# A change to a kernel

A Trainium2 kernel in raw Bass. Each change is traced through the code before it is run; then its result is given, and at the end why.

## The inputs

The reference program's inputs, by name, type and shape:

~~~text
dense_ctx: float32 [2048, 16]
ids: int32 [2048, 32]
tbl_0: float32 [12500, 64]
tbl_1: float32 [1000, 64]
tbl_2: float32 [12500, 64]
tbl_3: float32 [1250, 64]
tbl_4: float32 [1250, 64]
tbl_5: float32 [12500, 64]
tbl_6: float32 [12500, 64]
tbl_7: float32 [12500, 64]
tbl_8: float32 [1250, 64]
tbl_9: float32 [1000, 64]
tbl_10: float32 [12500, 64]
tbl_11: float32 [12500, 64]
tbl_12: float32 [1000, 64]
tbl_13: float32 [1250, 64]
tbl_14: float32 [125000, 64]
tbl_15: float32 [12500, 64]
tbl_16: float32 [12500, 64]
tbl_17: float32 [1250, 64]
tbl_18: float32 [12500, 64]
tbl_19: float32 [1250, 64]
tbl_20: float32 [1000, 64]
tbl_21: float32 [125000, 64]
tbl_22: float32 [1000, 64]
tbl_23: float32 [12500, 64]
tbl_24: float32 [1250, 64]
tbl_25: float32 [1000, 64]
tbl_26: float32 [12500, 64]
tbl_27: float32 [1000, 64]
tbl_28: float32 [1250, 64]
tbl_29: float32 [12500, 64]
tbl_30: float32 [12500, 64]
tbl_31: float32 [12500, 64]
W_top1: float32 [272, 512]
b_top1: float32 [512]
W_top2: float32 [512, 256]
b_top2: float32 [256]
W_top3: float32 [256, 1]
L0_rec_kernel: float32 [64, 496, 64]
L0_rec_W: float32 [256, 496]
L0_rec_b: float32 [256]
~~~

## The kernel

This version passes the check below.

~~~python
from contextlib import ExitStack
import concourse.bass as bass
from concourse import mybir
NUM_FIELDS = 32
EMB = 64
BATCH = 2048
DENSE = 16
D1 = 256
H1 = 512
H2 = 256
P = 128
COLS = 512
DOUBLES = NUM_FIELDS // 2
CHUNK_TILES = (1, 3, 4, 4, 4)
CHUNKS = [(sum(CHUNK_TILES[:i]), tiles) for i, tiles in enumerate(CHUNK_TILES)]
NCHUNKS = len(CHUNKS)
assert sum(CHUNK_TILES) * P == BATCH
SLOTS = []
for _m in range(1, DOUBLES):
    SLOTS += [(_m, _j) for _j in range(_m)]
    if _m % 4 == 3:
        SLOTS += [(_m - 2, None), (_m, None)]
NSLOTS = len(SLOTS)
FIRST_SLOT = {m: SLOTS.index((m, 0)) for m in range(1, DOUBLES)}
SLOT_BLOCK = []
BLOCKS = []
for _m, _j in SLOTS:
    SLOT_BLOCK.append(len(BLOCKS))
    BLOCKS += [(_m, None, 0)] if _j is None else [(_m, _j, 0), (_m, _j, 1)]
NBLOCKS = len(BLOCKS)
NQUADS = NBLOCKS // 4
assert NBLOCKS == 248
GROUP_QUADS = 32
HALVES = 2
QUARTER = 32
NGROUPS = -(-NQUADS // GROUP_QUADS)
PHASE = 2
NPHASES = NSLOTS // PHASE
TURN_EVERY = 2
RING = 3
SUM_LAG = 2
PROD_BLOCKS = 16
PROD_QUADS = PROD_BLOCKS // 4
TURNS_AHEAD = 4
SPARE_AT = NQUADS - (NGROUPS - 1) * GROUP_QUADS
SPARE = 32 - SPARE_AT
assert HALVES * 4 * SPARE == DENSE
NSUMS = NGROUPS * HALVES
LAYER_TERMS = [NSUMS] * 4 + [4] * 2 + [2]
NOUTS = len(LAYER_TERMS)
H1_OUTS, H2_OUTS = 4, 6
FIRST_LAYER_PHASE = 4
K_PIECES = [(1, 3), (4, 5), (6, 7), (8, 9), (10, 11), (12, 13), (14, 14), (15, 15)]
def row_slots(m):
    return [s for s, (row, j) in enumerate(SLOTS) if row == m and j is not None]
def piece_range(piece):
    first, last = K_PIECES[piece]
    start = FIRST_SLOT[first]
    end = FIRST_SLOT[last + 1] if last + 1 < DOUBLES else NSLOTS
    return start, end
def piece_of(s):
    return next(n for n in range(len(K_PIECES)) if piece_range(n)[0] <= s < piece_range(n)[1])
def last_slot_of_double(j):
    return max(s for s, (m, p) in enumerate(SLOTS) if j in (m, p) or (p is None and j == m - 1))
LAST_SLOT = [last_slot_of_double(j) for j in range(DOUBLES)]
def pair_index(r, c):
    return r * NUM_FIELDS - r * (r + 1) // 2 + c - r - 1
def block_pairs(n):
    m, j, half = BLOCKS[n]
    if j is None:
        return (2 * m, 2 * m + 1), (2 * m - 2, 2 * m - 1)
    return (2 * j, 2 * m + half), (2 * j + 1, 2 * m + half)
def sum_rows():
    rows = [0] * (NSUMS * P)
    for n in range(NBLOCKS):
        quad = n // 4
        for half, pair in enumerate(block_pairs(n)):
            rows[(quad // GROUP_QUADS * HALVES + half) * P + n % 4 * 32 + quad % GROUP_QUADS] = pair_index(*pair)
    return rows
def quads_done(phase):
    if phase < 0:
        return 0
    if phase >= NPHASES - 1:
        return NQUADS
    return SLOT_BLOCK[(phase + 1) * PHASE] // 4
def program():
    steps = [("fold", 0, 0)]
    steps += [("turn", 0, j) for j in range(TURNS_AHEAD)]
    for i in range(NCHUNKS):
        for phase in range(NPHASES):
            steps += [("slot", i, s) for s in range(phase * PHASE, (phase + 1) * PHASE)]
            if i == 0:
                turned = [j for j in range(TURNS_AHEAD, DOUBLES) if FIRST_SLOT[j] // PHASE - 1 == phase]
            else:
                turn = TURNS_AHEAD + phase // TURN_EVERY
                turned = [turn] if phase % TURN_EVERY == TURN_EVERY - 1 and turn < DOUBLES else []
            steps += [("turn", i, j) for j in turned]
            turn = (phase - NPHASES) // TURN_EVERY + TURNS_AHEAD
            if i + 1 < NCHUNKS and phase % TURN_EVERY == TURN_EVERY - 1 and turn >= 0:
                steps.append(("turn", i + 1, turn))
            if phase < SUM_LAG and i > 0:
                late = range(quads_done(NPHASES - 1 + phase - SUM_LAG), quads_done(NPHASES + phase - SUM_LAG))
                steps += [("sum", i - 1, q) for q in late]
            done = range(quads_done(phase - SUM_LAG - 1), quads_done(phase - SUM_LAG))
            steps += [("sum", i, q) for q in done]
            k = (phase - FIRST_LAYER_PHASE) // TURN_EVERY
            if i > 0 and phase % TURN_EVERY == TURN_EVERY - 1 and 0 <= k < NOUTS:
                steps.append(("layer", i - 1, k))
    steps += [("sum", NCHUNKS - 1, q) for q in range(quads_done(NPHASES - 1 - SUM_LAG), NQUADS)]
    steps += [("layer", NCHUNKS - 1, k) for k in range(NOUTS)]
    return steps
PROGRAM = program()
RING_USES = [step for step in PROGRAM if step[0] in ("slot", "turn", "layer")]
RING_USE = {step: n for n, step in enumerate(RING_USES)}
TURN_USE = {step[1:]: n for n, step in enumerate(step for step in PROGRAM if step[0] == "turn")}
def ring_bank(kind, i, which):
    return 2 * (RING_USE[kind, i, which] % RING)
def wait(engine, semaphore, count):
    if count > 0:
        engine.wait_ge(semaphore, count)
def build(nc, tables, ids, dense_t, k_slots, w_cols, l0_b, w_top1, b_top1, w_top2, b_top2, w_top3, out):
    fp32 = mybir.dt.float32
    i32 = mybir.dt.int32
    u32 = mybir.dt.uint32
    ALU = mybir.AluOpType
    ACT = mybir.ActivationFunctionType
    with ExitStack() as ctx:
        def sb(name, shape, dt=fp32):
            return ctx.enter_context(nc.sbuf_tensor(name, shape, dt))
        def psum(name, shape):
            return ctx.enter_context(nc.psum_tensor(name, shape, fp32))
        def sem(name):
            return ctx.enter_context(nc.semaphore(name))
        k_sb = sb("k_sb", [P, NSLOTS, P])
        emb = sb("emb", [P, DOUBLES, 4, 2, EMB])
        emb_t = sb("emb_t", [P, DOUBLES, COLS])
        prod = sb("prod", [P, PROD_BLOCKS, COLS])
        ids_sb = sb("ids_sb", [P, BATCH // P, NUM_FIELDS], i32)
        ident = sb("ident", [P, P])
        row_sel = sb("row_sel", [P, 63])
        w_comb_sb = sb("w_comb_sb", [P, NSUMS, H1])
        b_comb_sb = sb("b_comb_sb", [P, H1 // P])
        w2_sb = sb("w2_sb", [P, H1 // P, H2])
        w3_sb = sb("w3_sb", [P, H2 // P])
        l0_b_sb = sb("l0_b_sb", [P, D1 // P])
        b1_sb = sb("b1_sb", [P, H1 // P])
        b2_sb = sb("b2_sb", [P, H2 // P])
        sums_sb = sb("sums_sb", [P, NSUMS, COLS])
        h1_sb = sb("h1_sb", [P, H1 // P, COLS])
        h2_sb = sb("h2_sb", [P, H2 // P, COLS])
        y_sb = sb("y_sb", [1, BATCH])
        w_cols_sb, w1_sb = h1_sb[:, 0:D1 // P, :], h1_sb[:, D1 // P:, :]
        bilinear = psum("bilinear", [P, 2 * RING, COLS])
        sums = psum("sums", [P, HALVES, COLS])
        s_ids = [sem(f"s_ids{n}") for n in range(2)]
        s_k = [sem(f"s_k{n}") for n in range(len(K_PIECES))]
        s_factors = sem("s_factors")
        s_weights = sem("s_weights")
        s_consts = sem("s_consts")
        s_ident = sem("s_ident")
        s_folded = sem("s_folded")
        s_folded_out = sem("s_folded_out")
        s_gathered = [sem(f"s_gathered{j}") for j in range(DOUBLES)]
        s_turned = sem("s_turned")
        s_emb_t = sem("s_emb_t")
        s_bilinear = sem("s_bilinear")
        s_prod = sem("s_prod")
        s_summed = sem("s_summed")
        s_sums_out = sem("s_sums_out")
        s_dense = sem("s_dense")
        s_layer = sem("s_layer")
        s_layer_out = sem("s_layer_out")
        s_stored = sem("s_stored")
        def cols(i):
            return CHUNKS[i][1] * P
        def gathered_count(i):
            return 32 * (CHUNKS[i][0] + CHUNKS[i][1])
        block = ctx.enter_context(nc.Block())
        @block.sync
        def _(sp):
            ids_by_tile = ids.rearrange("(t p) f -> p t f", p=P)
            first = CHUNK_TILES[0]
            sp.dma_start(ids_sb[:, 0:first, :], ids_by_tile[:, 0:first, :]).then_inc(s_ids[0], 16)
            for piece in range(len(K_PIECES)):
                start, end = piece_range(piece)
                sp.dma_start(k_sb[:, start:end, :], k_slots[:, start:end, :]).then_inc(s_k[piece], 16)
                if piece == 0:
                    sp.dma_start(ids_sb[:, first:, :], ids_by_tile[:, first:, :]).then_inc(s_ids[1], 16)
            for i in range(NCHUNKS):
                at = CHUNKS[i][0] * P
                sp.wait_ge(s_sums_out, (i + 1) * NSUMS)
                for b in range(8):
                    row = 32 * (b % 4) + SPARE_AT
                    sp.dma_start(sums_sb[row:row + SPARE, NSUMS - HALVES + b // 4, 0:cols(i)],
                                 dense_t[b * SPARE:(b + 1) * SPARE, at:at + cols(i)]).then_inc(s_dense, 16)
            sp.wait_ge(s_layer_out, NCHUNKS * NOUTS)
            sp.dma_start(out, y_sb[:]).then_inc(s_stored, 16)
            sp.wait_ge(s_stored, 16)
        @block.gpsimd
        def _(pool):
            pool.wait_ge(s_ids[0], 16)
            for i, (start, tiles) in enumerate(CHUNKS):
                if i == 1:
                    pool.wait_ge(s_consts, 1)
                    pool.wait_ge(s_ids[1], 16)
                for j in range(DOUBLES):
                    if i > 0:
                        pool.wait_ge(s_turned, TURN_USE[i - 1, j] + 1)
                    for f in (2 * j, 2 * j + 1):
                        for t in range(tiles):
                            nc.gpsimd.indirect_dma_start(
                                emb[:, j, t, f % 2, :], None, tables[f],
                                bass.IndirectOffsetOnAxis(ap=ids_sb[:, start + t, f:f + 1].bitcast(u32), axis=0),
                            ).then_inc(s_gathered[j], 16)
                    if i == 0 and j == 0:
                        pool.wait_ge(s_consts, 1)
                        nc.gpsimd.affine_select(out=ident[:], in_=ident[:], compare_op=ALU.not_equal, fill=1.0,
                                                base=0, pattern=[[-1, P]], channel_multiplier=1).then_inc(s_ident, 1)
        @block.scalar
        def _(act):
            factors = (
                (w_cols_sb, w_cols.rearrange("(k p) n -> p k n", p=P)),
                (w1_sb, w_top1[0:D1, :].rearrange("(k p) n -> p k n", p=P)),
                (l0_b_sb[:], l0_b),
                (b1_sb[:], b_top1),
            )
            for dst, src in factors:
                act.dma_start(dst, src).then_inc(s_factors, 16)
            weights = [
                (w2_sb[:], w_top2.rearrange("(g p) n -> p g n", p=P)),
                (w3_sb[:], w_top3),
                (b2_sb[:], b_top2),
            ]
            for b in range(8):
                row = 32 * (b % 4) + SPARE_AT
                weights.append((w_comb_sb[row:row + SPARE, NSUMS - HALVES + b // 4, :],
                                w_top1[D1 + b * SPARE:D1 + (b + 1) * SPARE, :]))
            for dst, src in weights:
                act.dma_start(dst, src).then_inc(s_weights, 16)
            def turn_out(i, j):
                act.wait_ge(s_turned, TURN_USE[i, j] + 1)
                if i > 0:
                    act.wait_ge(s_prod, (i - 1) * NSLOTS + LAST_SLOT[j] + 1)
                nc.scalar.activation(emb_t[:, j, 0:cols(i)], bilinear[:, ring_bank("turn", i, j), 0:cols(i)],
                                     ACT.Copy).then_inc(s_emb_t, 1)
            def group_out(i, g):
                act.wait_ge(s_summed, i * NQUADS + min(GROUP_QUADS * (g + 1), NQUADS))
                wait(act, s_layer, (i - 1) * NOUTS + H1_OUTS)
                for half in range(HALVES):
                    nc.scalar.activation(sums_sb[:, g * HALVES + half, 0:cols(i)], sums[:, half, 0:cols(i)],
                                         ACT.Copy).then_inc(s_sums_out, 1)
            def layer_out(i, k):
                n = cols(i)
                source = bilinear[:, ring_bank("layer", i, k), 0:n]
                act.wait_ge(s_layer, i * NOUTS + k + 1)
                if k < H1_OUTS:
                    nc.scalar.activation(h1_sb[:, k, 0:n], source, ACT.Relu,
                                         bias=b_comb_sb[:, k:k + 1]).then_inc(s_layer_out, 1)
                elif k < H2_OUTS:
                    m = k - H1_OUTS
                    nc.scalar.activation(h2_sb[:, m, 0:n], source, ACT.Relu,
                                         bias=b2_sb[:, m:m + 1]).then_inc(s_layer_out, 1)
                else:
                    at = CHUNKS[i][0] * P
                    nc.scalar.activation(y_sb[:, at:at + n], source[0:1, :], ACT.Copy).then_inc(s_layer_out, 1)
            for kind, i, which in PROGRAM:
                if kind == "turn":
                    turn_out(i, which)
                elif kind == "sum" and ((which + 1) % GROUP_QUADS == 0 or which == NQUADS - 1):
                    group_out(i, which // GROUP_QUADS)
                elif kind == "layer":
                    layer_out(i, which)
        @block.vector
        def _(dve):
            nc.vector.memset(ident[:], 0.0).then_inc(s_consts, 1)
            nc.vector.memset(row_sel[:], 0.0).then_inc(s_consts, 1)
            dve.wait_ge(s_consts, 2)
            nc.vector.memset(row_sel[:, 31:32], 1.0).then_inc(s_consts, 1)
            dve.wait_ge(s_factors, 16 * 4)
            dve.wait_ge(s_folded, 1)
            nc.vector.tensor_tensor(b_comb_sb[:], bilinear[:, NSUMS, 0:H1 // P], b1_sb[:], ALU.add).then_inc(s_folded_out, 1)
            for at, g in enumerate(reversed(range(NSUMS))):
                dve.wait_ge(s_folded, at + 2)
                if g >= NSUMS - HALVES:
                    parts_out = [slice(32 * b, 32 * b + SPARE_AT) for b in range(4)]
                else:
                    parts_out = [slice(0, P)]
                for rows in parts_out:
                    last = nc.vector.tensor_copy(w_comb_sb[rows, g, :], bilinear[rows, g, :])
                last.then_inc(s_folded_out, 1)
            def multiply(i, s):
                m, j = SLOTS[s]
                n = cols(i)
                g = i * NSLOTS + s
                bank = ring_bank("slot", i, s)
                quad = i * NQUADS + SLOT_BLOCK[s] // 4
                at = (i * NBLOCKS + SLOT_BLOCK[s]) % PROD_BLOCKS
                wait(dve, s_summed, quad - PROD_QUADS + 1)
                dve.wait_ge(s_bilinear, g + 1)
                if j is None:
                    nc.vector.tensor_tensor(prod[EMB:P, at, 0:n], bilinear[EMB:P, bank, 0:n],
                                            emb_t[EMB:P, m - 1, 0:n], ALU.mult)
                    last = nc.vector.tensor_tensor(prod[0:EMB, at, 0:n], bilinear[0:EMB, bank + 1, 0:n],
                                                   emb_t[0:EMB, m, 0:n], ALU.mult)
                else:
                    last = nc.vector.tensor_tensor(prod[:, at:at + 2, 0:n], bilinear[:, bank:bank + 2, 0:n],
                                                   emb_t[:, j:j + 1, 0:n].to_broadcast([P, 2, n]), ALU.mult)
                last.then_inc(s_prod, 1)
            for kind, i, which in PROGRAM:
                if kind == "slot":
                    multiply(i, which)
        @block.tensor
        def _(pe):
            def fold():
                pe.wait_ge(s_factors, 16 * 4)
                for m in range(H1 // P):
                    for k in range(D1 // P):
                        last = nc.tensor.matmul(bilinear[:, NSUMS, m:m + 1], w1_sb[:, k, m * P:(m + 1) * P],
                                                l0_b_sb[:, k:k + 1], start=k == 0, stop=k == D1 // P - 1)
                last.then_inc(s_folded, 1)
                for g in reversed(range(NSUMS)):
                    for k in range(D1 // P):
                        last = nc.tensor.matmul(bilinear[:, g, :], w_cols_sb[:, k, g * P:(g + 1) * P], w1_sb[:, k, :],
                                                start=k == 0, stop=k == D1 // P - 1)
                    last.then_inc(s_folded, 1)
                pe.wait_ge(s_consts, 3)
                pe.wait_ge(s_ident, 1)
                pe.wait_ge(s_folded_out, 1 + NSUMS)
            def ring_free(kind, i, which):
                use = RING_USE[kind, i, which] - RING
                if use < 0:
                    return
                kind, i, which = RING_USES[use]
                if kind == "slot":
                    pe.wait_ge(s_prod, i * NSLOTS + which + 1)
                elif kind == "turn":
                    pe.wait_ge(s_emb_t, TURN_USE[i, which] + 1)
                else:
                    pe.wait_ge(s_layer_out, i * NOUTS + which + 1)
            def turn(i, j):
                ring_free("turn", i, j)
                pe.wait_ge(s_gathered[j], gathered_count(i))
                for t in range(CHUNKS[i][1]):
                    last = nc.tensor.transpose(bilinear[:, ring_bank("turn", i, j), t * P:(t + 1) * P],
                                               emb[:, j, t, :, :], ident[:])
                last.then_inc(s_turned, 1)
            def slot(i, s):
                m, j = SLOTS[s]
                n = cols(i)
                bank = ring_bank("slot", i, s)
                if i == 0 and (s == 0 or piece_of(s) != piece_of(s - 1)):
                    pe.wait_ge(s_k[piece_of(s)], 16)
                if j == 0:
                    pe.wait_ge(s_emb_t, TURN_USE[i, m] + 1)
                ring_free("slot", i, s)
                low = m if j is not None else m - 1
                for row, double in ((0, low), (EMB, m)):
                    for col in range(0, P, QUARTER):
                        last = nc.tensor.matmul(bilinear[col:col + QUARTER, bank + row // EMB, 0:n],
                                                k_sb[row:row + EMB, s, col:col + QUARTER],
                                                emb_t[row:row + EMB, double, 0:n], start=True, stop=True,
                                                tile_position=(row, col))
                last.then_inc(s_bilinear, 1)
            def slot_of_block(n):
                return max(s for s in range(NSLOTS) if SLOT_BLOCK[s] <= n)
            def sum_quad(i, quad):
                n = cols(i)
                group, pos = divmod(quad, GROUP_QUADS)
                if pos == 0:
                    wait(pe, s_sums_out, i * NSUMS + group * HALVES)
                pe.wait_ge(s_prod, i * NSLOTS + slot_of_block(4 * quad + 3) + 1)
                at = (i * NBLOCKS + 4 * quad) % PROD_BLOCKS
                for half in range(HALVES):
                    rows = slice(half * EMB, (half + 1) * EMB)
                    for b in range(4):
                        last = nc.tensor.matmul(sums[32 * b:32 * b + 32, half, 0:n], row_sel[rows, 31 - pos:63 - pos],
                                                prod[rows, at + b, 0:n], start=pos == 0,
                                                stop=pos == GROUP_QUADS - 1 or quad == NQUADS - 1,
                                                tile_position=(half * EMB, 32 * b))
                last.then_inc(s_summed, 1)
            def layer(i, k):
                n = cols(i)
                if i == 0 and k == 0:
                    pe.wait_ge(s_weights, 16 * 11)
                ring_free("layer", i, k)
                if k < H1_OUTS:
                    pe.wait_ge(s_sums_out, (i + 1) * NSUMS)
                elif k < H2_OUTS:
                    pe.wait_ge(s_layer_out, i * NOUTS + H1_OUTS)
                else:
                    pe.wait_ge(s_layer_out, i * NOUTS + H2_OUTS)
                for term in range(LAYER_TERMS[k]):
                    if k < H1_OUTS:
                        if term == NSUMS - HALVES:
                            pe.wait_ge(s_dense, (i + 1) * (16 * 8))
                        weights, x = w_comb_sb[:, term, k * P:(k + 1) * P], sums_sb[:, term, 0:n]
                    elif k < H2_OUTS:
                        weights, x = w2_sb[:, term, (k - H1_OUTS) * P:(k - H1_OUTS + 1) * P], h1_sb[:, term, 0:n]
                    else:
                        weights, x = w3_sb[:, term:term + 1], h2_sb[:, term, 0:n]
                    last = nc.tensor.matmul(bilinear[0:weights.shape[1], ring_bank("layer", i, k), 0:n], weights, x,
                                            start=term == 0, stop=term == LAYER_TERMS[k] - 1)
                last.then_inc(s_layer, 1)
            for kind, i, which in PROGRAM:
                if kind == "fold":
                    fold()
                elif kind == "turn":
                    turn(i, which)
                elif kind == "slot":
                    slot(i, which)
                elif kind == "sum":
                    sum_quad(i, which)
                elif kind == "layer":
                    layer(i, which)
def kernel(**inputs):
    import numpy as np
    import concourse.bacc as bacc
    from concourse.bass_utils import run_bass_kernel_spmd
    nc = bacc.Bacc("TRN2", target_bir_lowering=False, num_devices=1)
    arrays = {}
    def give(name, a):
        a = np.ascontiguousarray(a)
        arrays[name] = a
        return nc.dram_tensor(name, a.shape, mybir.dt.from_np(a.dtype), kind="ExternalInput").ap()
    def columns(v):
        return np.asarray(v).reshape(-1, P).T
    tables = [give(f"table_{f}", inputs[f"tbl_{f}"]) for f in range(NUM_FIELDS)]
    ids = give("ids", inputs["ids"])
    dense_t = give("dense_t", np.asarray(inputs["dense_ctx"]).T)
    k = np.asarray(inputs["L0_rec_kernel"])
    operands = np.zeros((2, EMB, NSLOTS, 2, EMB), k.dtype)
    for s, (m, j) in enumerate(SLOTS):
        if j is None:
            operands[0, :, s, 1] = k[:, pair_index(2 * m - 2, 2 * m - 1), :].T
            operands[1, :, s, 0] = k[:, pair_index(2 * m, 2 * m + 1), :]
        else:
            for half in range(2):
                for r in range(2):
                    operands[half, :, s, r] = k[:, pair_index(2 * j + r, 2 * m + half), :]
    k_slots = give("k_slots", operands.reshape(P, NSLOTS, P))
    w_cols = give("w_cols", np.asarray(inputs["L0_rec_W"])[:, sum_rows()])
    l0_b = give("l0_b", columns(inputs["L0_rec_b"]))
    w_top1 = give("w_top1", inputs["W_top1"])
    b_top1 = give("b_top1", columns(inputs["b_top1"]))
    w_top2 = give("w_top2", inputs["W_top2"])
    b_top2 = give("b_top2", columns(inputs["b_top2"]))
    w_top3 = give("w_top3", columns(inputs["W_top3"]))
    out = nc.dram_tensor("out", (1, BATCH), mybir.dt.float32, kind="ExternalOutput").ap()
    build(nc, tables, ids, dense_t, k_slots, w_cols, l0_b, w_top1, b_top1, w_top2, b_top2, w_top3, out)
    r = run_bass_kernel_spmd(nc, [arrays], core_ids=[0])
    return np.asarray(r.results[0]["out"]).reshape(BATCH, 1)
~~~

## The check

Each version is built for the chip and then run in the instruction-level simulator with its race detector on. The run must end, and the outputs must be finite and agree with the reference within bounds. A version can fail by a data race, a semaphore race, a deadlock, NaN or inf, wrong values, a read of memory that it has not written, or a refusal by the build. The simulator fills memory that was never written with NaN and refuses most reads of bytes that still belong to an earlier tile. The race detector takes semaphore waits and drains, with what follows from them, as order. Queue order serves between TensorE's matmuls and transposes, except in the row-tile case below; on another engine it does not order a compute instruction's write after an earlier compute instruction's read, whatever the distance. It also counts as data races, when nothing orders them, two engines on one PSUM bank and 32-partition quadrant, reads included; two matmuls from different row tiles of one tiling mode into one bank and quadrant; and two Pool instructions in which different Q7 cores both read or both write the same 16 partitions, the cores being counted from each operand's start partition. A wait on an engine's compute instruction covers its earlier compute instructions. Most reads of SBUF or PSUM bytes last written under another tensor's name are refused, padding included.

## Change 1, to the kernel above

~~~diff
--- before.py
+++ after.py
@@ -15,13 +15,19 @@
 CHUNKS = [(sum(CHUNK_TILES[:i]), tiles) for i, tiles in enumerate(CHUNK_TILES)]
 NCHUNKS = len(CHUNKS)
 assert sum(CHUNK_TILES) * P == BATCH
-SLOTS = []
+BATCHED_FIELDS = 8
+BATCHED_DOUBLES = BATCHED_FIELDS // 2
+FIRST_BATCHED = 8
+BATCHED = BATCHED_FIELDS * 2 * (DOUBLES - FIRST_BATCHED)
+OPERANDS = []
 for _m in range(1, DOUBLES):
-    SLOTS += [(_m, _j) for _j in range(_m)]
+    OPERANDS += [(_m, _j) for _j in range(_m)]
     if _m % 4 == 3:
-        SLOTS += [(_m - 2, None), (_m, None)]
+        OPERANDS += [(_m - 2, None), (_m, None)]
+NOPERANDS = len(OPERANDS)
+FIRST_OPERAND = {m: OPERANDS.index((m, 0)) for m in range(1, DOUBLES)}
+SLOTS = [(m, j) for m, j in OPERANDS if m < FIRST_BATCHED or j is None or j >= BATCHED_DOUBLES]
 NSLOTS = len(SLOTS)
-FIRST_SLOT = {m: SLOTS.index((m, 0)) for m in range(1, DOUBLES)}
 SLOT_BLOCK = []
 BLOCKS = []
 for _m, _j in SLOTS:
@@ -29,37 +35,39 @@
     BLOCKS += [(_m, None, 0)] if _j is None else [(_m, _j, 0), (_m, _j, 1)]
 NBLOCKS = len(BLOCKS)
 NQUADS = NBLOCKS // 4
-assert NBLOCKS == 248
+assert NBLOCKS % 4 == 0 and 2 * NBLOCKS + BATCHED == 496
 GROUP_QUADS = 32
 HALVES = 2
 QUARTER = 32
 NGROUPS = -(-NQUADS // GROUP_QUADS)
-PHASE = 2
-NPHASES = NSLOTS // PHASE
-TURN_EVERY = 2
 RING = 3
-SUM_LAG = 2
-PROD_BLOCKS = 16
+SUM_LAG = 4
+PROD_BLOCKS = 12
 PROD_QUADS = PROD_BLOCKS // 4
+BATCH_PRODS = 3
 TURNS_AHEAD = 4
-SPARE_AT = NQUADS - (NGROUPS - 1) * GROUP_QUADS
+TURN_EVERY = 4
+FIRST_LAYER = 8
+LAYER_EVERY = 4
+FIRST_BATCH_AFTER = 20
+REDUCE_LAG = 2
+BATCHED_AT = NQUADS - (NGROUPS - 1) * GROUP_QUADS
+BATCHED_ROWS = BATCHED // (HALVES * 4)
+SPARE_AT = BATCHED_AT + BATCHED_ROWS
 SPARE = 32 - SPARE_AT
-assert HALVES * 4 * SPARE == DENSE
+assert HALVES * 4 * SPARE == DENSE and BATCHED_ROWS % BATCHED_FIELDS == 0
 NSUMS = NGROUPS * HALVES
 LAYER_TERMS = [NSUMS] * 4 + [4] * 2 + [2]
 NOUTS = len(LAYER_TERMS)
 H1_OUTS, H2_OUTS = 4, 6
-FIRST_LAYER_PHASE = 4
 K_PIECES = [(1, 3), (4, 5), (6, 7), (8, 9), (10, 11), (12, 13), (14, 14), (15, 15)]
-def row_slots(m):
-    return [s for s, (row, j) in enumerate(SLOTS) if row == m and j is not None]
 def piece_range(piece):
     first, last = K_PIECES[piece]
-    start = FIRST_SLOT[first]
-    end = FIRST_SLOT[last + 1] if last + 1 < DOUBLES else NSLOTS
+    start = FIRST_OPERAND[first]
+    end = FIRST_OPERAND[last + 1] if last + 1 < DOUBLES else NOPERANDS
     return start, end
-def piece_of(s):
-    return next(n for n in range(len(K_PIECES)) if piece_range(n)[0] <= s < piece_range(n)[1])
+def piece_of_row(m):
+    return next(n for n, (first, last) in enumerate(K_PIECES) if first <= m <= last)
 def last_slot_of_double(j):
     return max(s for s, (m, p) in enumerate(SLOTS) if j in (m, p) or (p is None and j == m - 1))
 LAST_SLOT = [last_slot_of_double(j) for j in range(DOUBLES)]
@@ -70,49 +78,80 @@
     if j is None:
         return (2 * m, 2 * m + 1), (2 * m - 2, 2 * m - 1)
     return (2 * j, 2 * m + half), (2 * j + 1, 2 * m + half)
+def batched_row(m, c):
+    half, n = divmod(((m - FIRST_BATCHED) * 2 + c) * BATCHED_FIELDS, 4 * BATCHED_ROWS)
+    return half, n // BATCHED_ROWS * 32 + BATCHED_AT + n % BATCHED_ROWS
 def sum_rows():
     rows = [0] * (NSUMS * P)
     for n in range(NBLOCKS):
         quad = n // 4
         for half, pair in enumerate(block_pairs(n)):
             rows[(quad // GROUP_QUADS * HALVES + half) * P + n % 4 * 32 + quad % GROUP_QUADS] = pair_index(*pair)
+    for m in range(FIRST_BATCHED, DOUBLES):
+        for c in range(2):
+            half, row = batched_row(m, c)
+            for r in range(BATCHED_FIELDS):
+                rows[(NSUMS - HALVES + half) * P + row + r] = pair_index(r, 2 * m + c)
     return rows
-def quads_done(phase):
-    if phase < 0:
-        return 0
-    if phase >= NPHASES - 1:
-        return NQUADS
-    return SLOT_BLOCK[(phase + 1) * PHASE] // 4
+def units(i):
+    tiles = CHUNKS[i][1]
+    batches = [(m, t) for m in range(FIRST_BATCHED, DOUBLES) for t in range(tiles)]
+    after = SLOTS.index((FIRST_BATCHED, BATCHED_DOUBLES)) if i == 0 else FIRST_BATCH_AFTER
+    order, done = [], 0
+    for s in range(NSLOTS):
+        order.append(("slot", i, s))
+        while done < len(batches) and after + done * (NSLOTS - after) / len(batches) <= s:
+            order.append(("batch", i, batches[done]))
+            done += 1
+    order += [("batch", i, b) for b in batches[done:]]
+    return order
+def row_of(unit):
+    kind, i, which = unit
+    return SLOTS[which][0] if kind == "slot" else which[0]
+UNITS = [units(i) for i in range(NCHUNKS)]
+ALL_UNITS = [unit for order in UNITS for unit in order]
+FIRST_OF_ROW = [{m: next(u for u in order if row_of(u) == m) for m in range(1, DOUBLES)} for order in UNITS]
+def last_slot_of_quad(quad):
+    return max(s for s in range(NSLOTS) if SLOT_BLOCK[s] <= 4 * quad + 3)
 def program():
     steps = [("fold", 0, 0)]
     steps += [("turn", 0, j) for j in range(TURNS_AHEAD)]
-    for i in range(NCHUNKS):
-        for phase in range(NPHASES):
-            steps += [("slot", i, s) for s in range(phase * PHASE, (phase + 1) * PHASE)]
-            if i == 0:
-                turned = [j for j in range(TURNS_AHEAD, DOUBLES) if FIRST_SLOT[j] // PHASE - 1 == phase]
-            else:
-                turn = TURNS_AHEAD + phase // TURN_EVERY
-                turned = [turn] if phase % TURN_EVERY == TURN_EVERY - 1 and turn < DOUBLES else []
-            steps += [("turn", i, j) for j in turned]
-            turn = (phase - NPHASES) // TURN_EVERY + TURNS_AHEAD
-            if i + 1 < NCHUNKS and phase % TURN_EVERY == TURN_EVERY - 1 and turn >= 0:
+    sums, reduces = [], []
+    for at, (kind, i, which) in enumerate(ALL_UNITS):
+        steps.append((kind, i, which))
+        if kind == "slot":
+            quads = [q for q in range(NQUADS) if last_slot_of_quad(q) == which]
+            sums += [(at + SUM_LAG, ("sum", i, q)) for q in quads]
+            if which == NSLOTS - 1:
+                sums.append((at + SUM_LAG + 6, ("join", i, 0)))
+            if i > 0 and which % TURN_EVERY == TURN_EVERY - 1 and TURNS_AHEAD + which // TURN_EVERY < DOUBLES:
+                steps.append(("turn", i, TURNS_AHEAD + which // TURN_EVERY))
+            turn = (which - NSLOTS) // TURN_EVERY + TURNS_AHEAD
+            if i + 1 < NCHUNKS and which % TURN_EVERY == TURN_EVERY - 1 and turn >= 0:
                 steps.append(("turn", i + 1, turn))
-            if phase < SUM_LAG and i > 0:
-                late = range(quads_done(NPHASES - 1 + phase - SUM_LAG), quads_done(NPHASES + phase - SUM_LAG))
-                steps += [("sum", i - 1, q) for q in late]
-            done = range(quads_done(phase - SUM_LAG - 1), quads_done(phase - SUM_LAG))
-            steps += [("sum", i, q) for q in done]
-            k = (phase - FIRST_LAYER_PHASE) // TURN_EVERY
-            if i > 0 and phase % TURN_EVERY == TURN_EVERY - 1 and 0 <= k < NOUTS:
+            k = (which - FIRST_LAYER) // LAYER_EVERY
+            if i > 0 and which % LAYER_EVERY == LAYER_EVERY - 1 and 0 <= k < NOUTS:
                 steps.append(("layer", i - 1, k))
-    steps += [("sum", NCHUNKS - 1, q) for q in range(quads_done(NPHASES - 1 - SUM_LAG), NQUADS)]
+        else:
+            reduces += [(at + REDUCE_LAG * (half + 1), ("reduce", i, (*which, half))) for half in range(HALVES)]
+        if i == 0:
+            ahead = ALL_UNITS[at + 1:at + 4]
+            steps += [("turn", 0, row_of(u)) for u in ahead[-1:] if u[1] == 0 and row_of(u) >= TURNS_AHEAD
+                      and FIRST_OF_ROW[0][row_of(u)] == u]
+        while reduces and reduces[0][0] <= at:
+            steps.append(reduces.pop(0)[1])
+        while sums and sums[0][0] <= at:
+            steps.append(sums.pop(0)[1])
+    steps += [step for at, step in reduces] + [step for at, step in sums]
     steps += [("layer", NCHUNKS - 1, k) for k in range(NOUTS)]
     return steps
 PROGRAM = program()
-RING_USES = [step for step in PROGRAM if step[0] in ("slot", "turn", "layer")]
+RING_USES = [step for step in PROGRAM if step[0] in ("slot", "batch", "turn", "layer")]
 RING_USE = {step: n for n, step in enumerate(RING_USES)}
 TURN_USE = {step[1:]: n for n, step in enumerate(step for step in PROGRAM if step[0] == "turn")}
+BATCH_USE = {step[1:]: n for n, step in enumerate(step for step in PROGRAM if step[0] == "batch")}
+REDUCE_USE = {step[1:]: n for n, step in enumerate(step for step in PROGRAM if step[0] == "reduce")}
+BATCHES_TO = [sum(1 for i, b in BATCH_USE if i < chunk) for chunk in range(NCHUNKS + 1)]
 def ring_bank(kind, i, which):
     return 2 * (RING_USE[kind, i, which] % RING)
 def wait(engine, semaphore, count):
@@ -131,10 +170,13 @@
             return ctx.enter_context(nc.psum_tensor(name, shape, fp32))
         def sem(name):
             return ctx.enter_context(nc.semaphore(name))
-        k_sb = sb("k_sb", [P, NSLOTS, P])
-        emb = sb("emb", [P, DOUBLES, 4, 2, EMB])
+        k_sb = sb("k_sb", [P, NOPERANDS, P])
+        emb_first = sb("emb_first", [P, 2, 4, BATCHED_FIELDS, EMB])
+        emb = sb("emb", [P, DOUBLES - BATCHED_DOUBLES, 4, 2, EMB])
         emb_t = sb("emb_t", [P, DOUBLES, COLS])
         prod = sb("prod", [P, PROD_BLOCKS, COLS])
+        batch_prod = sb("batch_prod", [P, BATCH_PRODS, 2, COLS])
+        batch_sums = sb("batch_sums", [P, 4, HALVES, P])
         ids_sb = sb("ids_sb", [P, BATCH // P, NUM_FIELDS], i32)
         ident = sb("ident", [P, P])
         row_sel = sb("row_sel", [P, 63])
@@ -147,8 +189,8 @@
         b2_sb = sb("b2_sb", [P, H2 // P])
         sums_sb = sb("sums_sb", [P, NSUMS, COLS])
         h1_sb = sb("h1_sb", [P, H1 // P, COLS])
-        h2_sb = sb("h2_sb", [P, H2 // P, COLS])
-        y_sb = sb("y_sb", [1, BATCH])
+        h2_sb = sums_sb[:, 0:H2 // P, :]
+        y_sb = h1_sb[0:1, 0, :]
         w_cols_sb, w1_sb = h1_sb[:, 0:D1 // P, :], h1_sb[:, D1 // P:, :]
         bilinear = psum("bilinear", [P, 2 * RING, COLS])
         sums = psum("sums", [P, HALVES, COLS])
@@ -160,11 +202,16 @@
         s_ident = sem("s_ident")
         s_folded = sem("s_folded")
         s_folded_out = sem("s_folded_out")
-        s_gathered = [sem(f"s_gathered{j}") for j in range(DOUBLES)]
+        s_gathered_first = [[sem(f"s_gathered_first{n}_{j}") for j in range(BATCHED_DOUBLES)] for n in range(2)]
+        s_gathered = [sem(f"s_gathered{j}") for j in range(BATCHED_DOUBLES, DOUBLES)]
         s_turned = sem("s_turned")
         s_emb_t = sem("s_emb_t")
         s_bilinear = sem("s_bilinear")
         s_prod = sem("s_prod")
+        s_batch = sem("s_batch")
+        s_batch_prod = sem("s_batch_prod")
+        s_reduced = sem("s_reduced")
+        s_joined = sem("s_joined")
         s_summed = sem("s_summed")
         s_sums_out = sem("s_sums_out")
         s_dense = sem("s_dense")
@@ -173,8 +220,14 @@
         s_stored = sem("s_stored")
         def cols(i):
             return CHUNKS[i][1] * P
-        def gathered_count(i):
-            return 32 * (CHUNKS[i][0] + CHUNKS[i][1])
+        def gathered(i, j):
+            if j < BATCHED_DOUBLES:
+                return s_gathered_first[i % 2][j], sum(32 * tiles for _, tiles in CHUNKS[i % 2:i + 1:2])
+            return s_gathered[j - BATCHED_DOUBLES], 32 * (CHUNKS[i][0] + CHUNKS[i][1])
+        def fields_of(i, j, t):
+            if j < BATCHED_DOUBLES:
+                return emb_first[:, i % 2, t, 2 * j:2 * j + 2, :]
+            return emb[:, j - BATCHED_DOUBLES, t, :, :]
         block = ctx.enter_context(nc.Block())
         @block.sync
         def _(sp):
@@ -193,9 +246,9 @@
                     row = 32 * (b % 4) + SPARE_AT
                     sp.dma_start(sums_sb[row:row + SPARE, NSUMS - HALVES + b // 4, 0:cols(i)],
                                  dense_t[b * SPARE:(b + 1) * SPARE, at:at + cols(i)]).then_inc(s_dense, 16)
-            sp.wait_ge(s_layer_out, NCHUNKS * NOUTS)
-            sp.dma_start(out, y_sb[:]).then_inc(s_stored, 16)
-            sp.wait_ge(s_stored, 16)
+                sp.wait_ge(s_layer_out, (i + 1) * NOUTS)
+                sp.dma_start(out[:, at:at + cols(i)], y_sb[:, 0:cols(i)]).then_inc(s_stored, 16)
+            sp.wait_ge(s_stored, NCHUNKS * 16)
         @block.gpsimd
         def _(pool):
             pool.wait_ge(s_ids[0], 16)
@@ -204,14 +257,17 @@
                     pool.wait_ge(s_consts, 1)
                     pool.wait_ge(s_ids[1], 16)
                 for j in range(DOUBLES):
-                    if i > 0:
+                    if j >= BATCHED_DOUBLES and i > 0:
                         pool.wait_ge(s_turned, TURN_USE[i - 1, j] + 1)
+                    elif i > 1:
+                        pool.wait_ge(s_turned, TURN_USE[i - 2, j] + 1)
+                        pool.wait_ge(s_batch_prod, BATCHES_TO[i - 1])
                     for f in (2 * j, 2 * j + 1):
                         for t in range(tiles):
                             nc.gpsimd.indirect_dma_start(
-                                emb[:, j, t, f % 2, :], None, tables[f],
+                                fields_of(i, j, t)[:, f % 2, :], None, tables[f],
                                 bass.IndirectOffsetOnAxis(ap=ids_sb[:, start + t, f:f + 1].bitcast(u32), axis=0),
-                            ).then_inc(s_gathered[j], 16)
+                            ).then_inc(gathered(i, j)[0], 16)
                     if i == 0 and j == 0:
                         pool.wait_ge(s_consts, 1)
                         nc.gpsimd.affine_select(out=ident[:], in_=ident[:], compare_op=ALU.not_equal, fill=1.0,
@@ -241,11 +297,16 @@
                 act.wait_ge(s_turned, TURN_USE[i, j] + 1)
                 if i > 0:
                     act.wait_ge(s_prod, (i - 1) * NSLOTS + LAST_SLOT[j] + 1)
+                    if j >= FIRST_BATCHED:
+                        act.wait_ge(s_batch_prod, BATCH_USE[i - 1, (j, CHUNKS[i - 1][1] - 1)] + 1)
                 nc.scalar.activation(emb_t[:, j, 0:cols(i)], bilinear[:, ring_bank("turn", i, j), 0:cols(i)],
                                      ACT.Copy).then_inc(s_emb_t, 1)
             def group_out(i, g):
-                act.wait_ge(s_summed, i * NQUADS + min(GROUP_QUADS * (g + 1), NQUADS))
-                wait(act, s_layer, (i - 1) * NOUTS + H1_OUTS)
+                if g < NGROUPS - 1:
+                    act.wait_ge(s_summed, i * NQUADS + GROUP_QUADS * (g + 1))
+                else:
+                    act.wait_ge(s_joined, i + 1)
+                wait(act, s_layer, i * NOUTS)
                 for half in range(HALVES):
                     nc.scalar.activation(sums_sb[:, g * HALVES + half, 0:cols(i)], sums[:, half, 0:cols(i)],
                                          ACT.Copy).then_inc(s_sums_out, 1)
@@ -253,6 +314,8 @@
                 n = cols(i)
                 source = bilinear[:, ring_bank("layer", i, k), 0:n]
                 act.wait_ge(s_layer, i * NOUTS + k + 1)
+                if k == 0:
+                    wait(act, s_stored, i * 16)
                 if k < H1_OUTS:
                     nc.scalar.activation(h1_sb[:, k, 0:n], source, ACT.Relu,
                                          bias=b_comb_sb[:, k:k + 1]).then_inc(s_layer_out, 1)
@@ -261,13 +324,28 @@
                     nc.scalar.activation(h2_sb[:, m, 0:n], source, ACT.Relu,
                                          bias=b2_sb[:, m:m + 1]).then_inc(s_layer_out, 1)
                 else:
-                    at = CHUNKS[i][0] * P
-                    nc.scalar.activation(y_sb[:, at:at + n], source[0:1, :], ACT.Copy).then_inc(s_layer_out, 1)
+                    nc.scalar.activation(y_sb[:, 0:n], source[0:1, :], ACT.Copy).then_inc(s_layer_out, 1)
+            def reduce(i, m, t, c):
+                use = BATCH_USE[i, (m, t)]
+                act.wait_ge(s_batch_prod, use + 1)
+                if REDUCE_USE[i, (m, t, c)] == 2 * BATCHES_TO[i]:
+                    wait(act, s_joined, i)
+                half, row = batched_row(m, c)
+                for f in range(BATCHED_FIELDS):
+                    products = batch_prod[:, use % BATCH_PRODS, c, f * EMB:(f + 1) * EMB]
+                    last = nc.scalar.activation(products, products, ACT.Copy,
+                                                accum_out=batch_sums[:, t, half, row + f:row + f + 1])
+                last.then_inc(s_reduced, 1)
+            act.wait_ge(s_consts, 4)
             for kind, i, which in PROGRAM:
                 if kind == "turn":
                     turn_out(i, which)
-                elif kind == "sum" and ((which + 1) % GROUP_QUADS == 0 or which == NQUADS - 1):
+                elif kind == "sum" and (which + 1) % GROUP_QUADS == 0:
                     group_out(i, which // GROUP_QUADS)
+                elif kind == "join":
+                    group_out(i, NGROUPS - 1)
+                elif kind == "reduce":
+                    reduce(i, *which)
                 elif kind == "layer":
                     layer_out(i, which)
         @block.vector
@@ -276,6 +354,7 @@
             nc.vector.memset(row_sel[:], 0.0).then_inc(s_consts, 1)
             dve.wait_ge(s_consts, 2)
             nc.vector.memset(row_sel[:, 31:32], 1.0).then_inc(s_consts, 1)
+            nc.vector.memset(batch_sums[:], 0.0).then_inc(s_consts, 1)
             dve.wait_ge(s_factors, 16 * 4)
             dve.wait_ge(s_folded, 1)
             nc.vector.tensor_tensor(b_comb_sb[:], bilinear[:, NSUMS, 0:H1 // P], b1_sb[:], ALU.add).then_inc(s_folded_out, 1)
@@ -306,9 +385,19 @@
                     last = nc.vector.tensor_tensor(prod[:, at:at + 2, 0:n], bilinear[:, bank:bank + 2, 0:n],
                                                    emb_t[:, j:j + 1, 0:n].to_broadcast([P, 2, n]), ALU.mult)
                 last.then_inc(s_prod, 1)
+            def multiply_batch(i, m, t):
+                use = BATCH_USE[i, (m, t)]
+                bank = ring_bank("batch", i, (m, t))
+                wait(dve, s_reduced, 2 * (use - BATCH_PRODS + 1))
+                dve.wait_ge(s_batch, use + 1)
+                first = emb_first[:, i % 2, t, :, :].rearrange("p f e -> p (f e)").unsqueeze(1)
+                nc.vector.tensor_tensor(batch_prod[:, use % BATCH_PRODS, :, :], bilinear[:, bank:bank + 2, :],
+                                        first.to_broadcast([P, 2, COLS]), ALU.mult).then_inc(s_batch_prod, 1)
             for kind, i, which in PROGRAM:
                 if kind == "slot":
                     multiply(i, which)
+                elif kind == "batch":
+                    multiply_batch(i, *which)
         @block.tensor
         def _(pe):
             def fold():
@@ -323,7 +412,7 @@
                         last = nc.tensor.matmul(bilinear[:, g, :], w_cols_sb[:, k, g * P:(g + 1) * P], w1_sb[:, k, :],
                                                 start=k == 0, stop=k == D1 // P - 1)
                     last.then_inc(s_folded, 1)
-                pe.wait_ge(s_consts, 3)
+                pe.wait_ge(s_consts, 4)
                 pe.wait_ge(s_ident, 1)
                 pe.wait_ge(s_folded_out, 1 + NSUMS)
             def ring_free(kind, i, which):
@@ -333,49 +422,72 @@
                 kind, i, which = RING_USES[use]
                 if kind == "slot":
                     pe.wait_ge(s_prod, i * NSLOTS + which + 1)
+                elif kind == "batch":
+                    pe.wait_ge(s_batch_prod, BATCH_USE[i, which] + 1)
                 elif kind == "turn":
                     pe.wait_ge(s_emb_t, TURN_USE[i, which] + 1)
                 else:
                     pe.wait_ge(s_layer_out, i * NOUTS + which + 1)
             def turn(i, j):
                 ring_free("turn", i, j)
-                pe.wait_ge(s_gathered[j], gathered_count(i))
+                pe.wait_ge(*gathered(i, j))
                 for t in range(CHUNKS[i][1]):
                     last = nc.tensor.transpose(bilinear[:, ring_bank("turn", i, j), t * P:(t + 1) * P],
-                                               emb[:, j, t, :, :], ident[:])
+                                               fields_of(i, j, t), ident[:])
                 last.then_inc(s_turned, 1)
+            def row_ready(unit):
+                m, i = row_of(unit), unit[1]
+                if FIRST_OF_ROW[i][m] == unit:
+                    if i == 0:
+                        pe.wait_ge(s_k[piece_of_row(m)], 16)
+                    pe.wait_ge(s_emb_t, TURN_USE[i, m] + 1)
             def slot(i, s):
                 m, j = SLOTS[s]
                 n = cols(i)
                 bank = ring_bank("slot", i, s)
-                if i == 0 and (s == 0 or piece_of(s) != piece_of(s - 1)):
-                    pe.wait_ge(s_k[piece_of(s)], 16)
-                if j == 0:
-                    pe.wait_ge(s_emb_t, TURN_USE[i, m] + 1)
+                operand = OPERANDS.index((m, j))
+                row_ready(("slot", i, s))
                 ring_free("slot", i, s)
                 low = m if j is not None else m - 1
                 for row, double in ((0, low), (EMB, m)):
                     for col in range(0, P, QUARTER):
                         last = nc.tensor.matmul(bilinear[col:col + QUARTER, bank + row // EMB, 0:n],
-                                                k_sb[row:row + EMB, s, col:col + QUARTER],
+                                                k_sb[row:row + EMB, operand, col:col + QUARTER],
                                                 emb_t[row:row + EMB, double, 0:n], start=True, stop=True,
                                                 tile_position=(row, col))
                 last.then_inc(s_bilinear, 1)
-            def slot_of_block(n):
-                return max(s for s in range(NSLOTS) if SLOT_BLOCK[s] <= n)
+            def batch(i, m, t):
+                bank = ring_bank("batch", i, (m, t))
+                operand = FIRST_OPERAND[m]
+                row_ready(("batch", i, (m, t)))
+                ring_free("batch", i, (m, t))
+                for row in (0, EMB):
+                    for col in range(0, P, QUARTER):
+                        last = nc.tensor.matmul(bilinear[col:col + QUARTER, bank + row // EMB, :],
+                                                emb_t[row:row + EMB, m, t * P + col:t * P + col + QUARTER],
+                                                k_sb[row:row + EMB, operand:operand + BATCHED_DOUBLES, :],
+                                                start=True, stop=True, tile_position=(row, col))
+                last.then_inc(s_batch, 1)
+            def join(i):
+                pe.wait_ge(s_reduced, 2 * BATCHES_TO[i + 1])
+                for half in range(HALVES):
+                    for t in range(CHUNKS[i][1]):
+                        last = nc.tensor.matmul(sums[:, half, t * P:(t + 1) * P], batch_sums[:, t, half, :], ident[:],
+                                                start=False, stop=True)
+                last.then_inc(s_joined, 1)
             def sum_quad(i, quad):
                 n = cols(i)
                 group, pos = divmod(quad, GROUP_QUADS)
                 if pos == 0:
                     wait(pe, s_sums_out, i * NSUMS + group * HALVES)
-                pe.wait_ge(s_prod, i * NSLOTS + slot_of_block(4 * quad + 3) + 1)
+                pe.wait_ge(s_prod, i * NSLOTS + last_slot_of_quad(quad) + 1)
                 at = (i * NBLOCKS + 4 * quad) % PROD_BLOCKS
                 for half in range(HALVES):
                     rows = slice(half * EMB, (half + 1) * EMB)
                     for b in range(4):
                         last = nc.tensor.matmul(sums[32 * b:32 * b + 32, half, 0:n], row_sel[rows, 31 - pos:63 - pos],
                                                 prod[rows, at + b, 0:n], start=pos == 0,
-                                                stop=pos == GROUP_QUADS - 1 or quad == NQUADS - 1,
+                                                stop=pos == GROUP_QUADS - 1,
                                                 tile_position=(half * EMB, 32 * b))
                 last.then_inc(s_summed, 1)
             def layer(i, k):
@@ -408,8 +520,12 @@
                     turn(i, which)
                 elif kind == "slot":
                     slot(i, which)
+                elif kind == "batch":
+                    batch(i, *which)
                 elif kind == "sum":
                     sum_quad(i, which)
+                elif kind == "join":
+                    join(i)
                 elif kind == "layer":
                     layer(i, which)
 def kernel(**inputs):
@@ -428,8 +544,8 @@
     ids = give("ids", inputs["ids"])
     dense_t = give("dense_t", np.asarray(inputs["dense_ctx"]).T)
     k = np.asarray(inputs["L0_rec_kernel"])
-    operands = np.zeros((2, EMB, NSLOTS, 2, EMB), k.dtype)
-    for s, (m, j) in enumerate(SLOTS):
+    operands = np.zeros((2, EMB, NOPERANDS, 2, EMB), k.dtype)
+    for s, (m, j) in enumerate(OPERANDS):
         if j is None:
             operands[0, :, s, 1] = k[:, pair_index(2 * m - 2, 2 * m - 1), :].T
             operands[1, :, s, 0] = k[:, pair_index(2 * m, 2 * m + 1), :]
@@ -437,7 +553,7 @@
             for half in range(2):
                 for r in range(2):
                     operands[half, :, s, r] = k[:, pair_index(2 * j + r, 2 * m + half), :]
-    k_slots = give("k_slots", operands.reshape(P, NSLOTS, P))
+    k_slots = give("k_slots", operands.reshape(P, NOPERANDS, P))
     w_cols = give("w_cols", np.asarray(inputs["L0_rec_W"])[:, sum_rows()])
     l0_b = give("l0_b", columns(inputs["L0_rec_b"]))
     w_top1 = give("w_top1", inputs["W_top1"])
~~~

### Trace

1. The diff in order.
 - Constants: `OPERANDS` keeps the old list; `SLOTS` drops j < 4 for m >= 8; `PROD_BLOCKS` 16 to 12; `SUM_LAG` becomes 4 units; batch, turn, layer and reduce constants appear.
 - `batched_row`, `sum_rows`: rows of the last sums group for batched pairs.
 - `units`, `program`: PE/ACT/DVE order rebuilt; queues `sums` and `reduces`; new steps "batch", "reduce", "join".
 - SBUF: `emb_first`, smaller `emb` and `prod`, `batch_prod`, `batch_sums`; `h2_sb` aliases `sums_sb`, `y_sb` aliases `h1_sb`.
 - Semaphores: `s_gathered_first`, `s_batch`, `s_batch_prod`, `s_reduced`, `s_joined`; `s_consts` reaches 4.
 - SP stores per chunk; Pool gathers into two `emb_first` halves; ACT gets `reduce` and new waits; DVE `multiply_batch`; PE `batch`, `join`, `row_ready`. Host operands use `OPERANDS`.

2. Counts. `OPERANDS` has 120 + 8 = 128 entries. `SLOTS`: rows below 8 give 28 + 4 = 32, rows 8 to 15 give 60 + 4 = 64, so `NSLOTS` = 96. Blocks: 88 * 2 + 8 = 184; `NQUADS` = 46; `BATCHED` = 128, and 2 * 184 + 128 = 496 satisfies the assert. `NGROUPS` = 2, `BATCHED_AT` = 14, `BATCHED_ROWS` = 16, `SPARE_AT` = 30, `SPARE` = 2, and 8 * 2 = 16 = `DENSE`. `NSUMS` stays 4, so the fold still uses banks 0 to 4.

3. Does SBUF fit? Bytes per partition: k_sb 65536, emb_first 16384, emb 24576, emb_t 32768, prod 24576, batch_prod 12288, batch_sums 4096, ids 2048, ident 512, row_sel 252, w_comb 8192, w2 4096, sums_sb 8192, h1 8192, small vectors 56. The total is 211764; the Trainium skill gives about 208 KiB usable, 212992. About 1.2 KB remains, enough for small padding. PSUM is 6 + 2 = 8 banks.

4. Batch arithmetic. PE writes sample rows `col:col+32` of bank `bank + row // EMB` with 4 * 128 = 512 columns, one bank. Column j*128 + r*64 + e pairs with `emb_first` field 2j + r, element e. Row tiles 0 and 64 go to different banks. `reduce` sums 64 products into `row + f`, and `sum_rows` places `pair_index(f, 2m + c)` there. `join` adds the transpose with `start=False` to rows that the one-hot sums left at zero, after `s_reduced` covers the chunk. The layout agrees.

5. Are the inputs of a batch ready? `row_ready` waits for the k piece and `s_emb_t` at a row's first unit. In chunk 1, row 8 is turned after slot 19 and its first batch follows slot 20. `emb_first` needs j = 0..3; the turns of those four wait on their gathers earlier on PE, and DVE's `s_batch` wait inherits that. Closed.

6. Reuse. `turn_out` for j >= 8 waits on `s_batch_prod` of the preceding chunk's last tile. Pool waits `BATCHES_TO[i - 1]` before refilling a half. `batch_prod` is guarded by `s_reduced`, `batch_sums` by `s_joined` at a chunk's first reduce. `batch_sums` zeros are covered by ACT's `wait_ge(s_consts, 4)`. For `h2_sb`, `group_out` waits `s_layer >= i * NOUTS`; layer 6 of the previous chunk is placed at slot 35, while quad 31 ends at slot 66, so ACT order holds no cycle there. `y_sb` is stored before the next `layer_out` k = 0 because of `s_stored`.

7. The `prod` ring shrank to 3 quads. Can DVE always get a free quad? First slots: s0 to s5 take blocks 0-1, 2-3, 4-5, 6-7, 8-9, 10-11; s6 = (1, None) takes block 12, s7 takes 13, s8 takes 14, s9 takes 16. For s6 of chunk i, `quad = i * 46 + 3`, and `wait(dve, s_summed, quad - PROD_QUADS + 1)` asks for i * 46 + 1. That is the completion of sum (i, 0).

8. Chunk 0. `last_slot_of_quad(0)` = 1, so its key is 1 + 4 = 5 and PE issues the sum after slot 5. Slot 6 gets its value of 1 normally.

9. Chunk boundary. Let L be the unit index of slot 95 of chunk 0. Chunk 0's batches follow slots 32, 40, ..., 88, so slot 95 is its last unit. At L the queue receives quad 45 with key L + 4, then `sums.append((at + SUM_LAG + 6, ("join", i, 0)))` with key L + 10. At L + 2, slot 1 of chunk 1 appends ("sum", 1, 0) with key L + 6, behind the join. The loop `while sums and sums[0][0] <= at` looks only at the front. At L + 6 the front is the join, with key L + 10, so sum (1, 0) is not taken. It appears only after unit L + 10, which is slot 9 of chunk 1, since batches there begin at slot 20.

10. Can PE reach slot 9 without that sum? Chunk 1 ring uses run s3, turn 4, s4, s5, s6, s7, turn 5, s8, s9; layers start at slot 11. `RING` = 3, so `ring_free` for s8 names s6 and waits `s_prod >= 96 + 6 + 1` = 103. DVE's s6 first waits `s_summed >= 47`. PE has issued only chunk 0's 46 sums before s8, so `s_summed` stops at 46. PE's next sum lies after s9, behind PE's own wait at s8.
 - Could another instruction raise `s_summed`? Only `last.then_inc(s_summed, 1)` in `sum_quad` does.
 - Could DVE bypass s6? It executes `PROGRAM` in order, so s7 waits too.
 The cycle is PE s8 -> DVE s6 -> PE sum (1, 0) -> PE s8. No timing dissolves it.

11. Could a fault come earlier, in chunk 0? DVE's batch waits for reduces three batches back, which ACT runs four units after that batch; batches are about nine units apart. PSUM ring uses wait on the consumer of each kind. `join` 0 has not yet been issued when the cycle closes. No earlier race emerged from these accesses.

12. Forecast: the first chunk's units run, then PE stops at slot 8 of chunk 1 and DVE at slot 6. The delayed join at the queue's front holds back a sum that the 3-quad ring needs. This is certain on every schedule, and nothing found ranks before it, so a hang is expected.

Verdict before the run: it deadlocks (chance of passing: 3 in 100).

### Result

The version deadlocked.

~~~text
DeadlockException: Deadlock detected!
simulate(): machine quiescent with 42 timeline(s) still parked — deadlock:
  core 0 I-1951: parked on SemWait { wait: SyncWait { sync_type: semaphore, id: 143, ant_name: Some("s_joined"), wait_mode: sem_ge_imm, wait_value: Some(1), wait_reg: None }, receive_overhead_ns: 8 }
  core 0 I-4783: parked on SemWait { wait: SyncWait { sync_type: semaphore, id: 144, ant_name: Some("s_summed"), wait_mode: sem_ge_imm, wait_value: Some(47), wait_reg: None }, receive_overhead_ns: 11 }
  core 0 I-63: parked on SemWait { wait: SyncWait { sync_type: semaphore, id: 145, ant_name: Some("s_sums_out"), wait_mode: sem_ge_imm, wait_value: Some(4), wait_reg: None }, receive_overhead_ns: 0 }
  core 0 I-679: parked on SemWait { wait: SyncWait { sync_type: semaphore, id: 136, ant_name: Some("s_turned"), wait_mode: sem_ge_imm, wait_value: Some(23), wait_reg: None }, receive_overhead_ns: 8 }
  core 0 I-7863: parked on SemWait { wait: SyncWait { sync_type: semaphore, id: 139, ant_name: Some("s_prod"), wait_mode: sem_ge_imm, wait_value: Some(103), wait_reg: None }, receive_overhead_ns: 29 }
[cut]
~~~

## Trying a fix

Steps 9 and 10 found it: `s_prod` 103 is PE at s8, `s_summed` 47 is DVE at s6, and `s_joined` 1 is ACT's `group_out(0, 1)`. The join's key must not exceed L + 6, yet its place before sum (1, 0) must stay.

~~~diff
--- before.py
+++ after.py
@@ -124,5 +124,5 @@
             sums += [(at + SUM_LAG, ("sum", i, q)) for q in quads]
             if which == NSLOTS - 1:
-                sums.append((at + SUM_LAG + 6, ("join", i, 0)))
+                sums.append((at + SUM_LAG + 2, ("join", i, 0)))
             if i > 0 and which % TURN_EVERY == TURN_EVERY - 1 and TURNS_AHEAD + which // TURN_EVERY < DOUBLES:
                 steps.append(("turn", i, TURNS_AHEAD + which // TURN_EVERY))
~~~

The join now carries L + 6, the key of sum (1, 0), so both follow slot 5, join first, before slot 6 needs the sum. The latest reduces have key L + 3 and still precede the join. No space changes. The hidden risk is the join itself, not yet run: full-array matmuls follow quad 45's row-tiled ones into the same banks with only queue order, and later chunks were never exercised. A pass is more likely than not. Chance of passing: 77 in 100.

The patched version stopped with an error in the simulator.

~~~text
RuntimeError: I-9484: start=False matmul into sums outside an open accumulation group in that PSUM bank (none started, already stopped, or the data belongs to another group): missing start=True?
~~~

### A second try, on top of the first

The first fault is gone: by the printed order, I-9484 lies about 1,600 PE instructions after the old stop at s8, I-7863, beside `join(1)`. The message names a `start=False` matmul into `sums`, and offers "already stopped" among its reasons. `join` issues one matmul per tile and half, each with `stop=True`. `CHUNK_TILES` gives chunk 0 one tile, so `join(0)` closes each bank once and passes. Chunk 1 has three: the t = 0 matmul ends the group that quad 32 opened, so t = 1 likely finds it closed; the count places I-9484 within an instruction of it. The change's own `stop=True` set this off. A repair can keep the group open until the half's last tile. A new `start=True` would clear the bank's written-bits and lose the sums, so `stop` is the place.

~~~diff
--- before.py
+++ after.py
@@ -474,5 +474,5 @@
                     for t in range(CHUNKS[i][1]):
                         last = nc.tensor.matmul(sums[:, half, t * P:(t + 1) * P], batch_sums[:, t, half, :], ident[:],
-                                                start=False, stop=True)
+                                                start=False, stop=t == CHUNKS[i][1] - 1)
                 last.then_inc(s_joined, 1)
             def sum_quad(i, quad):
~~~

Each half now ends its group once, at the last tile, before `s_joined` lets ACT read it; chunk 0 is unchanged, and three- and four-tile chunks keep the bank open between tiles. Space and waits stay as they were. The risk is a refusal of something else: a join matmul that covers only part of the group's columns, or a later hazard in four-tile chunks or in the stores. A pass looks likely. Chance of passing: 80 in 100.

The patched version passed the check.

The pass confirms that both edits together clear the hang and the closed accumulation group; the patched version was not run on a chip, the first edit did not pass alone, and the second was not run alone. The first edit cures the hang, giving up four units of the join's delay for the last reduces. The second changes only a flag that the simulator checks. "must not exceed L + 6" is false: up to L + 8, after slot 7, the sum still precedes PE's wait at slot 8, so such a key would also break the cycle.

## Why change 1 failed

In a list popped only from its front, a later key holds back an earlier key that stands behind it; it is a hang where, as here, the held step must free something that a step issued before it waits for. That follows from the code's loop and its semaphore arithmetic. The kernel before the change had the same `s_summed` wait, but no join and four ring quads. A chip would hang too: the Trainium skill's page on debugging hangs lists unsatisfiable semaphore waits as a cause.

The second rule is the simulator's: as `join` is written here, its `start=False` matmul needs an accumulation group that is still open where it writes, so of the matmuls in `join` only the last of a half may carry `stop`. A `stop` on one quadrant does not close the others of its bank: at `pos` 31 `sum_quad` puts `stop` on four matmuls of a half, each on its own 32 partitions, and the check accepts it. Before the change `sum_quad` closed the last group itself, and no later matmul added to it. The Trainium skill's PSUM page says that the `last_mm` flag has no observable effect on the hardware, so the early stop is a fault that the simulator reports, not one shown to give wrong sums on a chip.

The trace in hindsight. The forecast was right about the hang. Steps 7, 9 and 10 decided it, and they hold. Step 3's "enough for small padding" was a guess about the builder; the run settles it, since the version built and was simulated. Step 4's "The layout agrees" for the join was not tested by that run, which stopped before the first join was issued. The patched version bears the layout out, full-width join included, but step 4 looked at `start=False` and passed over `stop=True`, which a chunk of several tiles repeats within one bank. The hang hid that second fault.

To carry over. When delayed steps with different lags share a list popped only from its front, check whether a longer lag holds back a step that frees a ring slot. Count that ring's depth across the chunk boundary, especially when the same change makes the ring smaller. Where a loop adds to one accumulation group, check also that only its last matmul closes the group, and count the loop for the largest chunk as well as the first.
